# Step schedule for splitting the expert weights into fp16 high and low parts during the first batch's mixer

A Trainium2 kernel in raw Bass, reviewed for correctness before it was run.

## The reference

~~~python
import numpy as np
import jax
import jax.numpy as jnp
def _softmax(x, axis=-1):
    return jax.nn.softmax(x, axis=axis)
def _gelu(x):
    return jax.nn.gelu(x, approximate=True)
def _silu(x):
    return jax.nn.silu(x)
def _sigmoid(x):
    return jax.nn.sigmoid(x)
def _layernorm(x, axis=-1, eps=1e-05):
    m = jnp.mean(x, axis=axis, keepdims=True)
    v = jnp.var(x, axis=axis, keepdims=True)
    return (x - m) / jnp.sqrt(v + eps)
def _scatter_add(tgt, idx, src, axis=0):
    return tgt.at[idx].add(src)
def _segment_sum(src, seg, n):
    return jax.ops.segment_sum(src, seg, n)
kernel_name = 'mk_audio_tower_d1_tok_audfeat1024_r4_504683'
def setup_inputs(seed: int=0):
    np.random.seed(seed)
    _w = jnp.asarray
    def _rec_inputs():
        import jax
        import jax.numpy as jnp
        _rk = jax.random.key(seed)
        x = -7.10856e-05 + 0.999911 * jax.random.normal(jax.random.fold_in(_rk, 1), (8, 750, 256), jnp.float32)
        return x
    x = _rec_inputs()
    def _L0_tok_setup():
        import jax, jax.numpy as jnp
        import numpy as np
        N_EMBD = 256
        RF = 2
        FAN_IN = N_EMBD * RF
        EPS = 1e-05
        key = jax.random.key(seed)
        kx, kw, kb = jax.random.split(key, 3)
        x = jax.random.normal(kx, (16, 1024, N_EMBD), dtype=jnp.float32)
        ln_gamma = jnp.ones((FAN_IN,), dtype=jnp.float32)
        ln_beta = jnp.zeros((FAN_IN,), dtype=jnp.float32)
        bound = 1.0 / np.sqrt(FAN_IN)
        W = jax.random.uniform(kw, (N_EMBD, FAN_IN), dtype=jnp.float32, minval=-bound, maxval=bound)
        b = jax.random.uniform(kb, (N_EMBD,), dtype=jnp.float32, minval=-bound, maxval=bound)
        return {'x': x, 'ln_gamma': ln_gamma, 'ln_beta': ln_beta, 'W': W, 'b': b}
    _L0_tok_all = _L0_tok_setup()
    _L0_tok_in = {k: v for k, v in _L0_tok_all.items() if k in ('ln_gamma', 'ln_beta', 'W', 'b')}
    del _L0_tok_all
    def _L0_attn_setup():
        import jax, jax.numpy as jnp
        import numpy as np
        D_MODEL = 256
        D_STATE = 32
        D_CONV = 4
        BATCH = 2
        SEQ = 512
        def _forward(x, W_in, W_out, conv_w, conv_b, A_log, D_param):
            B, L, D = x.shape
            N = A_log.shape[0]
            K = conv_w.shape[-1]
            proj = x @ W_in.T
            u, delta, BC = jnp.split(proj, 3, axis=-1)
            u_c = jnp.transpose(u, (0, 2, 1))
            u_c = jax.lax.conv_general_dilated(u_c, conv_w, window_strides=(1,), padding=[(K - 1, 0)], feature_group_count=D, dimension_numbers=('NCH', 'OIH', 'NCH'))
            u = jnp.transpose(u_c, (0, 2, 1)) + conv_b[None, None, :]
            delta = jax.nn.softplus(delta)
            A_T = -jnp.exp(A_log).T
            Bm = BC[..., :N]
            Cm = BC[..., N:2 * N]
            def step(h, xt):
                d_t, b_t, c_t, u_t = xt
                h = h * jnp.exp(d_t[:, :, None] * A_T[None]) + b_t[:, None, :] * u_t[:, :, None]
                y = jnp.einsum('bdn,bn->bd', h, c_t)
                return (h, y)
            h0 = jnp.zeros((B, D, N), x.dtype)
            xs = (jnp.swapaxes(delta, 0, 1), jnp.swapaxes(Bm, 0, 1), jnp.swapaxes(Cm, 0, 1), jnp.swapaxes(u, 0, 1))
            _, ys = jax.lax.scan(step, h0, xs)
            y = jnp.swapaxes(ys, 0, 1)
            out = (y + u * D_param[None, None, :]) @ W_out.T
            return out
        key = jax.random.key(seed)
        ks = jax.random.split(key, 7)
        x = jax.random.normal(ks[0], (BATCH, SEQ, D_MODEL), jnp.float32)
        W_in = jax.random.normal(ks[1], (3 * D_MODEL, D_MODEL), jnp.float32) / np.sqrt(D_MODEL).astype(np.float32)
        W_out = jax.random.normal(ks[2], (D_MODEL, D_MODEL), jnp.float32) / np.sqrt(D_MODEL).astype(np.float32)
        conv_w = jax.random.normal(ks[3], (D_MODEL, 1, D_CONV), jnp.float32) / np.sqrt(D_CONV).astype(np.float32)
        conv_b = 0.01 * jax.random.normal(ks[4], (D_MODEL,), jnp.float32)
        A_log = jax.random.uniform(ks[5], (D_STATE, D_MODEL), jnp.float32, minval=-3.0, maxval=-1.0)
        D_param = jnp.ones((D_MODEL,), jnp.float32)
        return {'x': x, 'W_in': W_in, 'W_out': W_out, 'conv_w': conv_w, 'conv_b': conv_b, 'A_log': A_log, 'D_param': D_param}
    _L0_attn_all = _L0_attn_setup()
    _L0_attn_in = {k: v for k, v in _L0_attn_all.items() if k in ('W_in', 'W_out', 'conv_w', 'conv_b', 'A_log', 'D_param')}
    del _L0_attn_all
    def _L0_ffn_setup():
        import jax, jax.numpy as jnp
        import numpy as np
        B, S, D, H, E = (4, 512, 256, 1024, 8)
        THRESHOLD = 0.5
        key = jax.random.key(seed)
        ks = jax.random.split(key, 7)
        s_in = 1.0 / np.sqrt(D)
        s_h = 1.0 / np.sqrt(H)
        return {'x': jax.random.normal(ks[0], (B, S, D), dtype=jnp.float32), 'Wg': jax.random.uniform(ks[1], (D, E), jnp.float32, -s_in, s_in), 'bg': jax.random.uniform(ks[2], (E,), jnp.float32, -s_in, s_in), 'W1': jax.random.uniform(ks[3], (E, D, H), jnp.float32, -s_in, s_in), 'b1': jax.random.uniform(ks[4], (E, H), jnp.float32, -s_in, s_in), 'W2': jax.random.uniform(ks[5], (E, H, D), jnp.float32, -s_h, s_h), 'b2': jax.random.uniform(ks[6], (E, D), jnp.float32, -s_h, s_h)}
    _L0_ffn_all = _L0_ffn_setup()
    _L0_ffn_in = {k: v for k, v in _L0_ffn_all.items() if k in ('Wg', 'bg', 'W1', 'b1', 'W2', 'b2')}
    del _L0_ffn_all
    return {'x': x, 'L0_tok_ln_gamma': _L0_tok_in['ln_gamma'], 'L0_tok_ln_beta': _L0_tok_in['ln_beta'], 'L0_tok_W': _L0_tok_in['W'], 'L0_tok_b': _L0_tok_in['b'], 'L0_attn_W_in': _L0_attn_in['W_in'], 'L0_attn_W_out': _L0_attn_in['W_out'], 'L0_attn_conv_w': _L0_attn_in['conv_w'], 'L0_attn_conv_b': _L0_attn_in['conv_b'], 'L0_attn_A_log': _L0_attn_in['A_log'], 'L0_attn_D_param': _L0_attn_in['D_param'], 'L0_ffn_Wg': _L0_ffn_in['Wg'], 'L0_ffn_bg': _L0_ffn_in['bg'], 'L0_ffn_W1': _L0_ffn_in['W1'], 'L0_ffn_b1': _L0_ffn_in['b1'], 'L0_ffn_W2': _L0_ffn_in['W2'], 'L0_ffn_b2': _L0_ffn_in['b2']}
def reference(x, L0_tok_ln_gamma, L0_tok_ln_beta, L0_tok_W, L0_tok_b, L0_attn_W_in, L0_attn_W_out, L0_attn_conv_w, L0_attn_conv_b, L0_attn_A_log, L0_attn_D_param, L0_ffn_Wg, L0_ffn_bg, L0_ffn_W1, L0_ffn_b1, L0_ffn_W2, L0_ffn_b2):
    import jax
    import jax.numpy as jnp
    def _L0_tok_ref(x, ln_gamma, ln_beta, W, b):
        import jax, jax.numpy as jnp
        import numpy as np
        N_EMBD = 256
        RF = 2
        FAN_IN = N_EMBD * RF
        EPS = 1e-05
        B, T, C = x.shape
        h = x.reshape(B, T // RF, C * RF)
        mu = jnp.mean(h, axis=-1, keepdims=True)
        var = jnp.mean(jnp.square(h - mu), axis=-1, keepdims=True)
        h = (h - mu) * jax.lax.rsqrt(var + EPS) * ln_gamma + ln_beta
        h = jnp.einsum('btf,ef->bte', h, W) + b
        return jax.nn.relu(h)
    def _L0_attn_ref(x, W_in, W_out, conv_w, conv_b, A_log, D_param):
        import jax, jax.numpy as jnp
        import numpy as np
        D_MODEL = 256
        D_STATE = 32
        D_CONV = 4
        BATCH = 2
        SEQ = 512
        def _forward(x, W_in, W_out, conv_w, conv_b, A_log, D_param):
            B, L, D = x.shape
            N = A_log.shape[0]
            K = conv_w.shape[-1]
            proj = x @ W_in.T
            u, delta, BC = jnp.split(proj, 3, axis=-1)
            u_c = jnp.transpose(u, (0, 2, 1))
            u_c = jax.lax.conv_general_dilated(u_c, conv_w, window_strides=(1,), padding=[(K - 1, 0)], feature_group_count=D, dimension_numbers=('NCH', 'OIH', 'NCH'))
            u = jnp.transpose(u_c, (0, 2, 1)) + conv_b[None, None, :]
            delta = jax.nn.softplus(delta)
            A_T = -jnp.exp(A_log).T
            Bm = BC[..., :N]
            Cm = BC[..., N:2 * N]
            def step(h, xt):
                d_t, b_t, c_t, u_t = xt
                h = h * jnp.exp(d_t[:, :, None] * A_T[None]) + b_t[:, None, :] * u_t[:, :, None]
                y = jnp.einsum('bdn,bn->bd', h, c_t)
                return (h, y)
            h0 = jnp.zeros((B, D, N), x.dtype)
            xs = (jnp.swapaxes(delta, 0, 1), jnp.swapaxes(Bm, 0, 1), jnp.swapaxes(Cm, 0, 1), jnp.swapaxes(u, 0, 1))
            _, ys = jax.lax.scan(step, h0, xs)
            y = jnp.swapaxes(ys, 0, 1)
            out = (y + u * D_param[None, None, :]) @ W_out.T
            return out
        return _forward(x, W_in, W_out, conv_w, conv_b, A_log, D_param)
    def _L0_ffn_ref(x, Wg, bg, W1, b1, W2, b2):
        import jax, jax.numpy as jnp
        import numpy as np
        B, S, D, H, E = (4, 512, 256, 1024, 8)
        THRESHOLD = 0.5
        b, s, d = x.shape
        x_flat = x.reshape(-1, d)
        probs = jax.nn.sigmoid(x_flat @ Wg + bg)
        mask = (probs > THRESHOLD).astype(x_flat.dtype)
        weights = probs * mask
        h = jax.nn.relu(jnp.einsum('td,edh->eth', x_flat, W1) + b1[:, None, :])
        expert_out = jnp.einsum('eth,ehd->etd', h, W2) + b2[:, None, :]
        combined = jnp.einsum('te,etd->td', weights, expert_out)
        return combined.reshape(b, s, d)
    h = _L0_tok_ref(x, L0_tok_ln_gamma, L0_tok_ln_beta, L0_tok_W, L0_tok_b)
    h = h + _L0_attn_ref(_layernorm(h, axis=-1), L0_attn_W_in, L0_attn_W_out, L0_attn_conv_w, L0_attn_conv_b, L0_attn_A_log, L0_attn_D_param)
    h = h + _L0_ffn_ref(_layernorm(h, axis=-1), L0_ffn_Wg, L0_ffn_bg, L0_ffn_W1, L0_ffn_b1, L0_ffn_W2, L0_ffn_b2)
    return h
_drawn_inputs = setup_inputs
def setup_inputs(seed=0):
    import zlib
    import numpy as np
    out = dict(_drawn_inputs(seed))
    spreads = {'L0_tok_ln_gamma': (1.0, 0.2), 'L0_tok_ln_beta': (0.0, 0.1), 'L0_attn_D_param': (1.0, 0.6)}
    factors = {'L0_attn_conv_b': 5.513,
     'L0_ffn_Wg': 3.643,
     'L0_ffn_bg': 27.481,
     'L0_ffn_W1': 3.202,
     'L0_ffn_b1': 33.19,
     'L0_ffn_b2': 26.338}
    for name, (base, spread) in spreads.items():
        noise = np.random.default_rng([zlib.crc32(name.encode()), seed]).standard_normal(out[name].shape)
        drawn = base * np.exp(spread * noise) if base else spread * noise
        out[name] = jnp.asarray(drawn.astype(out[name].dtype))
    for name, factor in factors.items():
        out[name] = (out[name] * factor).astype(out[name].dtype)
    return out
~~~

## The kernel before

This version passed the check below.

Parts that the change does not touch are left out, as marked.

~~~python
import numpy as np
import concourse.bass as bass
from concourse import mybir
from contextlib import ExitStack
F32 = mybir.dt.float32
F16 = mybir.dt.float16
BF16 = mybir.dt.bfloat16
ALU = mybir.AluOpType
ACT = mybir.ActivationFunctionType
AX = mybir.AxisListType
RADD = bass.bass_isa.ReduceOp.add
NB = 8
D = 256
RF = 2
T = 375
NT, P = 3, 125
DH = D // 128
FK = D * RF // 128
NS = 32
NP = NS // 2
ROWS = 2 * NS
RR = 3
DR = 3
SL = 3
E = 8
H = 1024
HJ = H // 128
STEPS = E * HJ
KC = 4
EPS = 1e-5
XS = 2.0 ** 11
WCAP = 2.0 ** 14
ZR = 2
HR = 4
LAG = 3
HW = 384
SR = 6
TENSORS = [(e, kind) for e in range(E - 2) for kind in range(2)] + [(e, kind) for kind in range(2) for e in (E - 2, E - 1)]
SLOT = [2, 3, 4, 5, 0, 1] * 2 + [4, 5, 0, 1]
AT_BC = 1
AT_SCAN, SCAN_STEPS = 4, 46
AT_OUT, AT_T2, AT_GATE, AT_WT, AT_B2 = 53, 56, 58, 61, 63
TO_X, TO_TOK, TO_T1 = 3, 5, 3
def at_row(k):
    return AT_SCAN + (k * SCAN_STEPS) // ROWS
def at_state(n):
    return AT_SCAN + (n * SCAN_STEPS) // NS
def at_pair(p):
    return AT_SCAN + (p * SCAN_STEPS) // NP
def row(k):
    if k == 0:
        return 0, 0
    if k == ROWS - 1:
        return 1, NS - 1
    return (0, (k + 1) // 2) if k % 2 else (1, k // 2 - 1)
def at_tensor(t):
    return 0 if t == 1 else 1 + (t - 2) * 52 // 14
TO_HIGH, TO_COPY, TO_LOW = 4, 5, (6, 7)
ROW_AT = {row(k): k for k in range(ROWS)}
CHAN = {"gamma": (FK,), "beta": (FK,), "conv_w": (DH, KC), "conv_b": (DH,), "a_log": (DH, NS), "d_par": (DH,),
        "wg": (DH, E), "b1": (E, HJ)}
def build(nc, x, tok_w, tok_b, chan, win, wout, bg, w1, w2, b2, out):
    with ExitStack() as ctx:
        def sb(name, shape, dt=F32):
            return ctx.enter_context(nc.sbuf_tensor(name, shape, dt))
        def sem(name):
            return ctx.enter_context(nc.semaphore(name))
        ident = sb("ident", [128, 128])
        pick = sb("pick", [96, NS], BF16)
        tokw_s = sb("tokw_s", [128, FK, D])
        win_s = sb("win_s", [128, DH, 2 * D])
        wbc_s = sb("wbc_s", [128, DH, 2, 3, NS])
        wout_s = sb("wout_s", [128, DH, D])
        chan_s = sb("chan_s", [128, chan.shape[1]])
        view, at = {}, 0
        for name, dims in CHAN.items():
            width = int(np.prod(dims))
            view[name] = chan_s[:, at:at + width]
            if len(dims) > 1:
                view[name] = view[name].rearrange("p (a b) -> p a b", a=dims[0])
            at += width
        gam_s, bet_s, cw_s, cb_s, a_s, d_s, wg_s, b1_s = view.values()
        bg_s = sb("bg_s", [P, E])
        row_s = sb("row_s", [33, D])
        b2_s = row_s[0:E, :]
        tokb_s = row_s[32:33, :]
        one = ident[32:33, 32:33]
        w1p = [sb(f"w1_{p}", [128, E, DH, H], F16) for p in ("hi", "lo")]
        w2p = [sb(f"w2_{p}", [128, E, HJ, D], F16) for p in ("hi", "lo")]
        ssq = sb("ssq", [128, 3, E])
        ssr = sb("ssr", [128, 3, E])
        s_w = sb("s_w", [128, 2, E])
        i_w = sb("i_w", [128, 2, E])
        fb = sb("fb", [128, E])
        ih = sb("ih", [128, E])
        sh = sb("sh", [128, E])
        zs = sb("zs", [128, E])
        hb_s = sb("hb_s", [128, E, HJ])
        dsc = sb("dsc", [128, E])
        exps = sb("exps", [128, 3])
        nhalf = sb("nhalf", [P, NT])
        decay = sb("decay", [128, DR, DH, T])
        hs = sb("hs", [128, SL, DH, T])
        y = sb("y", [128, DH, T])
        up0 = sb("up0", [128, DH, T + KC - 1])
        part = up0[:, :, KC - 1:]
        u = sb("u", [128, DH, T])
        dl = sb("dl", [128, DH, T])
        h0 = sb("h0", [P, NT, D])
        bct = hs[0:96, 0, :, :]
        bcm = hs[0:96, 1, 0, :].bitcast(BF16).rearrange("p (k t) -> p k t", k=2)
        xh = hs[0:P, 0:2, :, :].rearrange("p s h t -> p (s h t)")[:, 0:NT * D].rearrange("p (j c) -> p j c", j=NT)
        xT2 = hs[:, 2, :, :]
        x_tok = sb("x_tok", [P, D * RF])
        xT0_s = sb("xT0", [128, FK * P])
        h0n = sb("h0n", [P, NT, D])
        xT1 = sb("xT1", [128, DH, T])
        stn = sb("stn", [P, 2, 6])
        mvn = sb("mvn", [P, 2, 2])
        ven = sb("ven", [P, 2])
        rsn = sb("rsn", [P, 2])
        bcf = sb("bcf", [96, T])
        bcs = bcf[:, :].bitcast(BF16).rearrange("p (g t) -> p g t", g=2)
        st = sb("st", [P, NT, 6])
        mv = sb("mv", [P, NT, 2])
        ve = sb("ve", [P, NT])
        rs = sb("rs", [P, NT])
        gz = sb("gz", [P, NT, E])
        gw = sb("gw", [P, NT, E])
        gwt = bcf[0:E, :]
        gsc = sb("gsc", [P, NT, E])
        FA = HR * T + NT * D + NT * D + 2 * T + HR * HW
        fa = sb("fa", [128, FA])
        raw = [fa[:, 2048 * n:2048 * (n + 1)] for n in range(2)]
        raw += [w[:, E - 2:E, :, :].rearrange("p e a b -> p (e a b)").bitcast(F32) for w in w1p + w2p]
        assert len(raw) == SR
        h32 = fa[:, 0:HR * T].rearrange("p (r t) -> p r t", r=HR)
        o = HR * T
        acc = fa[0:P, o:o + NT * D].rearrange("p (j c) -> p j c", j=NT)
        o += NT * D
        tmp = fa[0:P, o:o + NT * D].rearrange("p (j c) -> p j c", j=NT)
        o += NT * D
        x2 = [fa[:, o + n * T:o + (n + 1) * T].bitcast(F16).rearrange("p (h t) -> p h t", h=DH)
              for n in range(2)]
        o += 2 * T
        hp = [fa[:, o + n * HR * HW // 2:o + (n + 1) * HR * HW // 2].bitcast(F16).rearrange(
            "p (r t) -> p r t", r=HR) for n in range(2)]
        o += HR * HW
        assert o == FA and FA >= 2 * 2048
        gcur = sb("gcur", [P, NT, E])
        M = ctx.enter_context(nc.psum_tensor("M", [128, 4, 512], F32))
        Z = ctx.enter_context(nc.psum_tensor("Z", [128, ZR, 512], F32))
        O = ctx.enter_context(nc.psum_tensor("O", [128, 2, 512], F32))
        def place(b, j):
            if isinstance(b, int) and b == 0:
                rows_in = (x_tok[:, :], u[0:P, :, :].rearrange("p h t -> p (h t)")[:, 0:RF * D],
                           dl[0:P, :, :].rearrange("p h t -> p (h t)")[:, 0:RF * D])[j]
                return rows_in, hs[:, j, :, :].rearrange("p h t -> p (h t)")[:, 0:FK * P], M[:, 1 + j, :]
            return x_tok[:, :], xT0_s[:, :], M[:, RR, :]
        def low_done(n):
            return 2 * (n - 1)
        def before(t):
            return max((n + 1 for n in range(t) if SLOT[n] == SLOT[t]), default=0)
        def rows(tile):
            return tile // 2, slice((tile % 2) * D, (tile % 2) * D + D)
        names = """const_in tok_in ident_zero ident_set ident_ready a_exp a_ready_neg b1sq_ready pool_step
            x_in var_ready rstd_ready xhat0_ready xhat1_ready xhat2_ready xT0_psum xT0_ready a_cleared
            ahead_step xvar_ready xrstd_ready hvar_ready hrstd_ready h0n_ready beta_psum tokb_ready tokw_ready
            tok_psum h0_ready xT1_psum xT1_ready u_psum u_padded pad_zeroed delta_psum sp_ready delta_ready bc_psum
            bchi_ready bcs_ready decay_ready row_ready row_used scan_done part_ready y_added y_ready
            out_psum xT2_psum xT2_ready gate_psum gz_ready ge_ready gw_ready gwt_psum gwt_ready b2_psum
            base_ready gsc_ready x2hi_ready x2lo_ready gcur_ready act_step dve_step hpad_zeroed
            z_ready relu_done lo_done mm2_done evac_done acc_step acc_done acc_init out_done
            sq_done scale_done whi_ready ws_ready wlo_done wlo_first hscale_ready ab_done dve_passed pool_passed""".split()
        S = {n: sem(n) for n in names}
        raw_in = [sem(f"raw_in{n}") for n in range(SR)]
        block = ctx.enter_context(nc.Block())
        x_v = x.rearrange("b (j p r) c -> b j p (r c)", j=NT, p=P, r=RF)
        out_v = out.rearrange("b (j p) c -> b p j c", j=NT, p=P)
        def wait(eng, name, value):
            if not isinstance(value, int) or value > 0:
                eng.wait_ge(S[name], value)
        consts = [(chan_s, chan),
                  (tokw_s, tok_w.rearrange("(k p) n -> p k n", p=128)),
                  (tokb_s, tok_b.unsqueeze(0)),
                  (win_s, win[:, 0:2 * D].rearrange("(k p) n -> p k n", p=128)),
                  (wout_s, wout.rearrange("(k p) n -> p k n", p=128)),
                  (bg_s, bg.partition_broadcast(P)),
                  (b2_s, b2)]
        wbc_v = win[:, 2 * D:2 * D + 2 * NS].rearrange("(k p) (g n) -> p k g n", p=128, g=2)
        N_TOK = 16 * 3
        N_CONST = 16 * (len(consts) + 6) - N_TOK
        @block.sync
        def _(sp):
            def load_x(b, j):
                if not (isinstance(b, int) and b == 0):
                    sp.wait_ge(S["xT0_psum"], NT * b + j)
                sp.dma_start(place(b, j)[0], x_v[b, j]).then_inc(S["x_in"], 16)
            def load_weights(t):
                if before(t) == 1:
                    sp.wait_ge(S["wlo_first"], 1)
                elif before(t) > 1:
                    sp.wait_ge(S["wlo_done"], low_done(before(t)))
                e, kind = TENSORS[t]
                src = w2[e].rearrange("(j p) n -> p j n", p=128) if kind else w1[e].rearrange("(k p) n -> p k n", p=128)
                dst = raw[SLOT[t]].rearrange("p (k n) -> p k n", k=HJ if kind else DH)
                sp.dma_start(dst, src).then_inc(raw_in[SLOT[t]], 16)
            def store(b):
                sp.wait_ge(S["acc_done"], NT * E * (b + 1) + NT)
                sp.dma_start(out_v[b], acc).then_inc(S["out_done"], 16)
            for j in range(NT):
                load_x(0, j)
            for n, (dst, src) in enumerate(consts):
                sp.dma_start(dst[tuple(slice(None) for _ in dst.shape)], src).then_inc(
                    S["tok_in" if n < N_TOK // 16 else "const_in"], 16)
                if n == N_TOK // 16:
                    load_weights(0)
            for r in range(3):
                for g in range(2):
                    sp.dma_start(wbc_s[:, :, g, r, :], wbc_v[:, :, g, :]).then_inc(S["const_in"], 16)
            load_weights(1)
            load_x(1, 0)
            for t in range(2, 2 * E):
                load_weights(t)
                if t == 7:
                    load_x(1, 1)
                if t == 11:
                    load_x(1, 2)
            with sp.Fori(1, NB - 1) as i:
                for j in range(NT):
                    load_x(i + 1, j)
                store(i - 1)
            store(NB - 2)
            store(NB - 1)
            sp.wait_ge(S["out_done"], 16 * (NB + 1))
        @block.tensor
        def _(pe):
            mm = nc.tensor.matmul
            def transposes(dst, src, k, width):
                for j in range(NT):
                    last = nc.tensor.transpose(dst[0:width, j * P:(j + 1) * P],
                                               src[:, j, k * 128:k * 128 + width], ident[0:P, 0:P])
                return last
            def token_major(name, src, parts, w, bank):
                for j in range(NT):
                    b, cols = rows(j)
                    for k in range(parts):
                        last = mm(M[0:P, bank + b, cols], src[:, k, j * P:(j + 1) * P], w[:, k, :],
                                  start=(k == 0), stop=(k == parts - 1))
                    if j > 0:
                        last.then_inc(S[name], 1)
            def turn_x(b, j):
                pe.wait_ge(S["xhat0_ready"], NT * b + j + 1)
                x_rows, _, bank = place(b, j)
                if not (isinstance(b, int) and b == 0):
                    pe.wait_ge(S["xT1_ready"], NT * b + j)
                for k in range(FK):
                    last = nc.tensor.transpose(bank[:, k * P:(k + 1) * P], x_rows[:, k * 128:(k + 1) * 128],
# ... lines 259 to 364 left out
            def experts(f, s):
                first(f, s)
                if s < LAG:
                    return
                if s % HJ == LAG and s > HJ:
                    return
                if s % HJ == LAG + 1 and s > HJ:
                    second(f, s - LAG - 1)
# ... lines 373 to 409 left out
        def _(act):
            fn = nc.scalar.activation
            ACT_STEPS = 2
# ... lines 413 to 498 left out
            def square_weights(t):
                e, kind = TENSORS[t]
                hi = (w1p if kind == 0 else w2p)[0][:, e, :, :].rearrange("p a b -> p (a b)")
                act.wait_ge(raw_in[SLOT[t]], 16 * SLOT[:t + 1].count(SLOT[t]))
                if e >= E - 2:
                    act.wait_ge(S["wlo_done"], low_done(max(n for n in range(2 * E) if SLOT[n] == 2 + 2 * kind) + 1))
                fn(hi, raw[SLOT[t]], ACT.Square, accum_out=ssq[:, kind, e:e + 1]).then_inc(S["sq_done"], 1)
            def weight_high(t):
                e, kind = TENSORS[t]
                hi = (w1p if kind == 0 else w2p)[0][:, e, :, :].rearrange("p a b -> p (a b)")
                act.wait_ge(S["scale_done"], t + 1)
                fn(hi, raw[SLOT[t]], ACT.Copy, scale=s_w[:, kind, e:e + 1]).then_inc(S["whi_ready"], 1)
# ... lines 511 to 515 left out
            def prepare(s):
                for t in range(1, 2 * E):
                    if s == at_tensor(t) and t > 1:
                        square_weights(t)
                    if s == at_tensor(t) + TO_HIGH:
                        weight_high(t)
                    if s == at_tensor(t) + TO_COPY:
                        scale_weights(t)
            nc.scalar.preload_act_table_set("natural_log_exp_and_others")
# ... lines 525 to 561 left out
        def _(dve):
            v = nc.vector
            per_batch = {}
            NORM = ({"variance": "xvar_ready", "rstd": "xrstd_ready", "rows": "xhat0_ready"},
                    {"variance": "hvar_ready", "rstd": "hrstd_ready", "rows": "xhat1_ready"})
            def stats(b, j, which):
                if which == 0:
                    dve.wait_ge(S["x_in"], 16 * (NT * b + j + 1))
                else:
                    dve.wait_ge(S["h0n_ready"], NT * b + j + 1)
                v.bn_stats(stn[:, which, :], x_tok[:, :] if which == 0 else h0n[:, j, :]).then_inc(S["ahead_step"], 1)
            def moments(b, j, which):
                wait(dve, NORM[which]["rows"], NT * b + j)
# ... lines 575 to 581 left out
            def normalise(b, j, which):
                dve.wait_ge(S[NORM[which]["rstd"]], NT * b + j + 1)
                src, dst = (x_tok[:, :], x_tok[:, :]) if which == 0 else (h0n[:, j, :], xT0_s[0:P, 0:D])
                v.tensor_scalar(dst, src, mvn[:, which, 0:1], rsn[:, which:which + 1],
                                ALU.subtract, ALU.mult).then_inc(S[NORM[which]["rows"]], 1)
            def first_norm(which):
                for j in range(NT):
                    if which:
                        dve.wait_ge(S["h0n_ready"], j + 1)
                    elif j == 0:
                        dve.wait_ge(S["x_in"], 16 * NT)
                    v.bn_stats(st[:, j, :], h0n[:, j, :] if which else place(0, j)[0]).then_inc(S["ahead_step"], 1)
                dve.wait_ge(S["ahead_step"], 2 * NT * which + NT)
                if which:
# ... lines 596 to 601 left out
                for j in range(NT):
                    src, dst = (h0n[:, j, :], place(0, j)[1][0:P, 0:D]) if which else [place(0, j)[0]] * 2
                    v.tensor_scalar(dst, src, mv[:, j, 0:1], rs[:, j:j + 1], ALU.subtract,
                                    ALU.mult).then_inc(S[NORM[which]["rows"]], 1)
            def batch(b, more):
                count = [0]
                base = 0 if isinstance(b, int) and b == 0 else b * per_batch["steps"]
                def step(ins):
                    ins.then_inc(S["dve_step"], 1)
                    count[0] += 1
                    return count[0]
                def done(n):
                    dve.wait_ge(S["dve_step"], base + n)
# ... lines 615 to 632 left out
                for k in range(KC):
                    if k:
                        done(n)
                    for h in range(DH):
                        if k == 0:
                            n = step(v.tensor_scalar(u[:, h, :], up0[:, h, 0:T], cw_s[:, h, 0:1], cb_s[:, h:h + 1],
                                                     ALU.mult, ALU.add))
                        else:
                            n = step(v.scalar_tensor_tensor(out=u[:, h, :], in0=up0[:, h, k:k + T],
                                                            scalar=cw_s[:, h, k:k + 1], in1=u[:, h, :],
# ... lines 643 to 679 left out
                def pair_sum(p):
                    dve.wait_ge(S["row_used"], ROWS * b + ROW_AT[1, 2 * p + 1] + 1)
                    if p > 1:
                        dve.wait_ge(S["y_added"], (NP - 1) * b + p - 1)
                    v.tensor_tensor(y[:, :, :] if p == 0 else part, hs[:, 2 * p % SL, :, :],
                                    hs[:, (2 * p + 1) % SL, :, :], ALU.add).then_inc(S["part_ready"], 1)
                drive(0)
# ... lines 687 to 765 left out
        def _(pool):
# ... lines 767 to 772 left out
            def ahead_power(b, j, which):
                pool.wait_ge(S["hvar_ready" if which else "xvar_ready"], NT * b + j + 1)
                g.tensor_tensor(rsn[:, which:which + 1], ven[:, which:which + 1], nhalf[:, 0:1],
                                ALU.pow).then_inc(S["hrstd_ready" if which else "xrstd_ready"], 1)
            def power(b):
                pool.wait_ge(S["var_ready"], b + 1)
# ... lines 779 to 820 left out
            def weight_low(t, half):
                e, kind = TENSORS[t]
                part_of = slice(half * 1024, half * 1024 + 1024)
                hi, lo = [w[:, e, :, :].rearrange("p a b -> p (a b)")[:, part_of] for w in (w1p if kind == 0 else w2p)]
                if half == 0:
                    pool.wait_ge(S["ws_ready"], t)
# ... lines 827 to 857 left out
            for s in range(STEPS):
                mixer(0, s, True)
                for t in range(1, 2 * E):
                    if s == at_tensor(t) + TO_LOW[1]:
                        weight_low(t, 1)
                    if s == at_tensor(t) and t > 1:
                        weight_scale(t)
                    if s == at_tensor(t) + TO_LOW[0]:
                        weight_low(t, 0)
            pool.wait_ge(S["ab_done"], 1)
# ... lines 868 to 883 left out
def kernel(**inputs):
    import concourse.bacc as bacc
    from concourse.bass_utils import run_bass_kernel_spmd as run
    def arr(name):
        return np.asarray(inputs[name])
    def channels(a):
        return np.moveaxis(a.reshape(a.shape[0] // 128, 128, -1), 1, 0).reshape(128, -1)
    by_channel = [arr("L0_tok_ln_gamma"), arr("L0_tok_ln_beta"), arr("L0_attn_conv_w").reshape(D, KC),
                  arr("L0_attn_conv_b"), arr("L0_attn_A_log").T, arr("L0_attn_D_param"), arr("L0_ffn_Wg"),
# ... lines 893 to 907 left out
    for name, a in given.items():
        a = np.ascontiguousarray(a)
        arrays[f"in_{name}"] = a
        args.append(nc.dram_tensor(f"in_{name}", a.shape, mybir.dt.from_np(a.dtype), kind="ExternalInput").ap())
    out = nc.dram_tensor("out_0", (NB, T, D), F32, kind="ExternalOutput").ap()
    build(nc, *args, out)
    r = run(nc, [arrays], core_ids=[0])
    return r.results[0]["out_0"]
~~~

## The change

During the 64 steps of the first batch's mixer, the expert weight tensors from tensor 1 on are scaled and split into fp16 high and low parts by Act and Pool. The change starts the tensors slightly closer together, at a pitch of 50/14 steps instead of 52/14. It also leaves an idle step between the two Pool halves of each low part, so that Pool's long subtractions are spread out and hold up the scan less. The pipeline still ends well inside the 64 steps.

~~~diff
--- before.py
+++ after.py
@@ -53,10 +53,10 @@
     if k == ROWS - 1:
         return 1, NS - 1
     return (0, (k + 1) // 2) if k % 2 else (1, k // 2 - 1)
 def at_tensor(t):
-    return 0 if t == 1 else 1 + (t - 2) * 52 // 14
-TO_HIGH, TO_COPY, TO_LOW = 4, 5, (6, 7)
+    return 0 if t == 1 else 1 + (t - 2) * 50 // 14
+TO_HIGH, TO_COPY, TO_LOW = 4, 5, (6, 8)
 ROW_AT = {row(k): k for k in range(ROWS)}
 CHAN = {"gamma": (FK,), "beta": (FK,), "conv_w": (DH, KC), "conv_b": (DH,), "a_log": (DH, NS), "d_par": (DH,),
         "wg": (DH, E), "b1": (E, HJ)}
 def build(nc, x, tok_w, tok_b, chan, win, wout, bg, w1, w2, b2, out):
~~~

## The check

The check is the build for the chip, then a run in the instruction-level simulator with its race detector on. The run must end, and the outputs must be finite and agree with the reference within bounds. The ways it can end:

A. it passes
B. a data race: two accesses to the same memory (SBUF, PSUM or DRAM) that nothing orders, a PSUM bank conflict among them
C. a semaphore race: a wait that different increments can meet, or an increment or clear that is not ordered with a wait and can change what the wait sees
D. deadlock or hang: instructions wait on each other for ever, whether the build finds the cycle, the simulator stops, or the run times out
E. NaN or inf turns up in an output or on the way
F. wrong values: finite, but they differ from the reference by more than the check allows
G. a read of memory that was never written or still holds another tile's data, or an access out of bounds
H. the build refuses the kernel: no space, an operand or instruction that the hardware rules do not allow, or a check of the builder such as low-precision accumulation
I. the chip stops the program with an error

## The review, before the run

The change only moves program positions. What matters is whether orders that were implicit in those positions still hold.

**New positions.** `at_tensor(1..15)` is now 0, 1, 4, 8, 11, 15, 18, 22, 26, 29, 33, 36, 40, 43, 47. The last low half falls at 47 + 8 = 55, below `STEPS` = 64, so every piece is still emitted once.

**Order of the low halves on Pool.** `low_done(n) = 2 * (n - 1)` turns a count of `wlo_done` into "tensors up to n-1 are finished". That holds only if Pool finishes the halves in tensor order.
- From tensor 2 on, the pitch is 3 or 4. `weight_low(t, 1)` at +8 precedes `weight_low(t+1, 0)` at +9 or later, so the order is kept.
- Tensors 1 and 2 start one step apart, at 0 and 1. The new order is (1,0) at 6, (2,0) at 7, (1,1) at 8, (2,1) at 9.
- Before the change, (1,1) and (2,0) both fell on step 7, and the ascending loop over `t` put (1,1) first.

**Reuse of raw[3].** `SLOT[1]` and `SLOT[7]` are both 3, so `before(7)` = 2. The load of tensor 7 therefore runs `sp.wait_ge(S["wlo_done"], low_done(before(t)))` with value 2. That value is now reached by (1,0) and (2,0). The second half of tensor 1 still has to be read from `raw[3][:, 1024:2048]` at step 8.

The subtraction itself is not shown. No buffer beside the raw slots is both of that size and free throughout the mixer, so the scaled weights likely sit in the raw slot. The sync engine has no later wait before the DMA into `raw[3]`, and `weight_low` waits on `ws_ready` only when `half == 0`. Nothing orders the DMA write against Pool's read. Sync reaches this wait early: loads 2 to 5 have no slot wait and load 6 waits only for `wlo_first`. The load should therefore leave as soon as the count reaches 2.

**Other slot reuses.** Load 6 uses `wlo_first`. Load 8 waits for 4, which comes after (2,1). Later loads wait for counts within the ordered part. These are safe.

**Last tensors, whose outputs overlay raw[2..5].**
- `square_weights(12)` and `(13)` wait for 12. That count is reached at step 15 + 8 = 23, well before 36.
- `square_weights(14)` waits for `low_done(13)` = 24, which is the second half of tensor 12. That half now sits at Pool step 36 + 8 = 44, while tensor 14 starts at step 43.
- Pool's `weight_scale(14)` at step 43 must wait for Act's `sq_done` of tensor 14, because it reduces `ssq`. Pool would then wait for Act while Act waits for a Pool instruction one step later.
- With the old numbers both fell on step 45, and loop order put the low half first.

So there is a second fault, a cycle between Act and Pool, far later than the `raw[3]` conflict. Which one is reported depends on whether the detector stops at the conflict. The conflict comes about 35 steps earlier.

**Checked and safe.**
- Act's order is intact: `TO_HIGH` and `TO_COPY` are unchanged, and `ws_ready` and `scale_done` still rise in tensor order.
- Tensor 14's low part lands on `raw[5][:, 0:1024]`, which `weight_low(13, 0)` reads at step 46, and Pool's own `pool_step` waits in `weight_scale(15)` at step 47 stand before `weight_low(14, 0)` at step 49; `weight_low(13, 1)` at step 48 reads the other half.
- The total of `wlo_done` is unchanged at 30.
- Shapes, dtypes, PSUM banks and arithmetic are untouched.
- The engines' steady loops over later batches do not call these functions in the lines shown.

**Least trusted place:** `TO_LOW = 4, 5, (6, 8)` combined with `at_tensor(1) = 0` and `at_tensor(2) = 1`, against the cumulative count in `low_done`.

Chances: A 2%, B 62%, C 2%, D 31%, E 0%, F 2%, G 1%, H 0%, I 0%.

Forecast: B.

## The result

The version failed with a data race.

~~~text
RaceCondition: Single-core race (core 0)
WRITE(w1_lo) without proper synchronization with prior op READ(w1_lo) which is Pool instruction #42, but this WRITE is only synchronized with Pool instructions through #41. The current op is SDMA packets on HWDGE queue of SP (qSPDynamicHW) engines 0,1,2,3,4,5,6,7,8,9,10,11,12,13,14,15 (#24 on engine 0).
Prior Instruction I-8187 :  PL TensorTensor out=[dt.float16@w2_lo_set+1024:[[16384, 128], [1, 1024]]] in=[dt.float32@w1_lo_set+7168:[[8192, 128], [1, 1024]], dt.float16@w2_hi_set+1024:[[16384, 128], [1, 1024]]] op=AluOpType.subtract  update:S[wlo_done]++1
Current Instruction I-79 :  SP DMACopy wait:S[wlo_done]>=2 out=[dt.float32@w1_lo_set+6144:[[8192, 128], [256, 8], [1, 256]]] in=[dt.float32@in_w2_set+786432:[[256, 128], [32768, 8], [1, 256]]] queue=qSPDynamicHW mode=Copy oob_is_err=True cce_op=AluOpType.bypass single_packet=False ant_dge_precooked=True  update:S[raw_in3]+=16
~~~

## The repair

A later version passed the same check. Against the failing version:

~~~diff
--- before.py
+++ after.py
@@ -48,20 +48,20 @@
 def at_pair(p):
     return AT_SCAN + (p * SCAN_STEPS) // NP
 def row(k):
     if k == 0:
         return 0, 0
     if k == ROWS - 1:
         return 1, NS - 1
     return (0, (k + 1) // 2) if k % 2 else (1, k // 2 - 1)
 def at_tensor(t):
-    return 0 if t == 1 else 1 + (t - 2) * 50 // 14
-TO_HIGH, TO_COPY, TO_LOW = 4, 5, (6, 8)
+    return 0 if t == 1 else 1 + (t - 2) * 54 // 14
+TO_HIGH, TO_COPY, TO_LOW = 4, 6, (7, 8)
 ROW_AT = {row(k): k for k in range(ROWS)}
 CHAN = {"gamma": (FK,), "beta": (FK,), "conv_w": (DH, KC), "conv_b": (DH,), "a_log": (DH, NS), "d_par": (DH,),
         "wg": (DH, E), "b1": (E, HJ)}
 def build(nc, x, tok_w, tok_b, chan, win, wout, bg, w1, w2, b2, out):
     with ExitStack() as ctx:
         def sb(name, shape, dt=F32):
             return ctx.enter_context(nc.sbuf_tensor(name, shape, dt))
         def sem(name):
             return ctx.enter_context(nc.semaphore(name))
~~~

## Why

The fault is a cumulative count whose meaning depends on the order of Pool's program. `low_done(n)` returns `2 * (n - 1)`. It assumes that when `wlo_done` reaches that value, both halves of tensors 1 to n-1 are finished.

The failing lines are `TO_HIGH, TO_COPY, TO_LOW = 4, 5, (6, 8)` together with `at_tensor(1)` = 0 and `at_tensor(2)` = 1. The low halves, written as (tensor, half), fall on these Pool steps:
- before the change, with (6, 7): (1,0) at 6; (1,1) and (2,0) both at 7, with (1,1) first because the loop takes `t` in ascending order; (2,1) at 8;
- after the change, with (6, 8): (1,0) at 6, (2,0) at 7, (1,1) at 8, (2,1) at 9.

The second increment of `wlo_done` now comes from (2,0), while (1,1) has still to read its source.

`SLOT[1]` and `SLOT[7]` are both 3, so `before(7)` is 2 and the load of tensor 7 waits for `low_done(2)` = 2.

The message matches in its wait value and its offsets. `raw[3]` is the part of `w1_lo` for the last two experts, which begins at fp32 offset 6 × 1024 = 6144. The prior read is at `w1_lo_set+7168`, which is 1024 further on, and it writes `w2_lo_set+1024`. That is the second half of tensor 1, `(0, 1)`. The DMA has `wait:S[wlo_done]>=2`, writes at 6144, and takes its source at 786432 = 3 × 1024 × 256. That is expert 3 of `w2`, tensor 7. Pool's read is #42 and the wait covers only through #41. By the count, #41 should be (2,0), though the message does not print it.

In the repair, `(6, 8)` → `(7, 8)` removes this race. The order becomes (1,0) at 7, (1,1) then (2,0) at 8, and (2,1) at 9. The second increment again belongs to tensor 1's last read. This is a cure, because the wait now really covers the read. The count still depends on Pool's program order, so another choice of steps could break it again.

The pitch change from 50 to 54 has no part in this race, since tensors 1 and 2 stay at 0 and 1 under any pitch. It does bear on a suspected second fault that the run did not reach.
- `square_weights(14)` on Act waits for `low_done(13)` = 24.
- In the failing version tensor 12 starts at 36 and tensor 14 at 43. Pool's program holds 23 increments up to the end of step 43. The 24th, (12,1), is at step 44.
- `weight_scale(14)` stands at Pool step 43, before (12,1) in code order. If it waits for `sq_done` of tensor 14, Pool waits for Act there, and Act waits for (12,1) behind it.
- With pitch 54, tensors 12 and 14 start at 39 and 47. (12,1) and `weight_scale(14)` share step 47, and `t` = 12 comes first.
- With `TO_LOW[1]` at 8, pitch 52 would put (12,1) at 46 and tensor 14 at 45, so the old pitch would not have been enough.

The body of `weight_scale` is left out above, so the deadlock is an inference (not run).

`TO_COPY` 5 → 6 keeps Act's copy one step before the first low half. It has no bearing on the race, because `weight_low` already waits on `ws_ready`. No run shows the three edits apart, so whether `(7, 8)` alone would pass is not settled. By the arithmetic it would clear the race and leave the suspected deadlock.

## On a chip

It would do harm whenever the load wins the race: expert 3's unscaled `w2` values would replace part of tensor 1's source, and the second half of expert 0's `w2` low part would be computed from the wrong weights. How often that happens depends on timing that no run above shows. This rests on the code and the tool message, and on the architecture page of the Trainium skill, which says that engines order themselves only through semaphores and that unsynchronised access to the same memory is a real hazard.

## The review in hindsight

The review was right and named the exact conflict. The deciding step was to list the low halves as (tensor, half) with their step numbers. It then asked which two of them make up the value 2: "That value is now reached by (1,0) and (2,0)." Joining this to `SLOT[1]` = `SLOT[7]` = 3 gave the buffer, the half and the waiting load, and all three are in the tool message.

It inferred that the source of the subtraction lies in the raw slot, since the lines that show it are left out. The message confirms this with its read at `w1_lo_set+7168`.

It also worked out the Act and Pool cycle at `low_done(13)` = 24, and ranked it second because the race stands about 35 steps earlier. The run stopped at the race, so the cycle remains untested. The repair's new pitch agrees with that arithmetic.

## What to carry to other kernels

A semaphore that counts completions does not name the work: below its full count, what a value stands for depends on the order in which the producer finishes. When a schedule constant moves, list the producer's increments in their new program order. For each wait value, check that the increments which reach it include every one the waiter needs. Do this above all where the spacing is irregular, as at the first two tensors here: the other neighbours stand three or four steps apart and kept their order.
